# A change to a kernel

A Trainium2 kernel in Tile. Each change is traced through the code before it is run; then its result is given, and at the end why.

## The inputs

From the reference program:

~~~python
kernel_name = 'mk_decoder_preln_d2_seqx_r4_07c152'
~~~

The reference program's inputs, by name, type and shape:

~~~text
x: float32 [8, 512, 256]
ctx_1024: float32 [8, 512, 256]
mask_Bx1xSxS2_ik1: int32 [8, 1, 512, 512]
mask_BxS2_bk0: bool [8, 512]
L0_attn_Wq: float32 [256, 256]
L0_attn_Wk: float32 [256, 256]
L0_attn_Wv: float32 [256, 256]
L0_attn_gamma: float32 [1]
L0_xattn_adj: float32 [512, 512]
L0_xattn_Wq: float32 [256, 256]
L0_xattn_bq: float32 [256]
L0_xattn_Wk: float32 [256, 256]
L0_xattn_bk: float32 [256]
L0_xattn_Wv: float32 [256, 256]
L0_xattn_bv: float32 [256]
L0_xattn_Wo: float32 [256, 256]
L0_xattn_bo: float32 [256]
L0_ffn_wqkv: float32 [2, 256, 1536]
L0_ffn_q_scale: float32 [2, 64]
L0_ffn_k_scale: float32 [2, 64]
L0_ffn_wo: float32 [2, 512, 256]
L0_ffn_ln_g: float32 [2, 256]
L0_ffn_ln_b: float32 [2, 256]
L0_ffn_w1: float32 [2, 256, 1364]
L0_ffn_b1: float32 [2, 1364]
L0_ffn_w2: float32 [2, 682, 256]
L0_ffn_b2: float32 [2, 256]
L1_attn_wq: float32 [256, 256]
L1_attn_bq: float32 [256]
L1_attn_wk: float32 [256, 256]
L1_attn_bk: float32 [256]
L1_attn_wv: float32 [256, 256]
L1_attn_bv: float32 [256]
L1_attn_wo: float32 [256, 256]
L1_attn_bo: float32 [256]
L1_xattn_ln_gamma: float32 [256]
L1_xattn_ln_beta: float32 [256]
L1_xattn_Wq: float32 [256, 512]
L1_xattn_Wkv: float32 [256, 1024]
L1_xattn_Wout: float32 [512, 256]
L1_ffn_router_w: float32 [256, 8]
L1_ffn_w1: float32 [8, 256, 1024]
L1_ffn_w2: float32 [8, 1024, 256]
~~~

## The kernel

This version passes the check below. Parts that the changes do not touch are left out, as marked.

~~~python
import heapq
import itertools
from contextlib import ExitStack, contextmanager, nullcontext
import numpy as np
import concourse.bass as bass
import concourse.tile as tile
from concourse import bass_isa, mybir
from concourse.masks import make_identity
F32 = mybir.dt.float32
F32R = mybir.dt.float32r
BF16 = mybir.dt.bfloat16
I32 = mybir.dt.int32
# ... lines 13 to 18 left out
DRAM = bass.MemoryType.DRAM
P = 128
B, S, C = 8, 512, 256
NST = S // P
NT = B * NST
# ... lines 24 to 34 left out
class Decoder:
    def __init__(self, ctx, tc, t):
        self.tc, self.nc, self.t = tc, tc.nc, t
        nc = self.nc
        self.const = ctx.enter_context(tc.tile_pool(name="const", bufs=1))
        self.wpool = ctx.enter_context(tc.tile_pool(name="weights", bufs=2))
        self.psum = None
        self.dram = ctx.enter_context(tc.tile_pool(name="dram", bufs=1, space=DRAM))
# ... lines 43 to 55 left out
    def alloc(self, pool, shape, dtype, tag, bufs=None):
        self.n_names += 1
        return pool.tile(shape, dtype, tag=tag, name=f"{tag}_{self.n_names}", bufs=bufs)
    @contextmanager
    def banks(self, name="psum", bufs=2):
        with self.tc.tile_pool(name=name, bufs=bufs, space=PSUM, reuse_waits="tile") as self.psum:
# ... lines 62 to 79 left out
        ps = self.bank(tag)
# ... lines 81 to 118 left out
    def transposed_rows(self, pool, rows, tag, bufs=2):
# ... lines 120 to 186 left out
        ps = self.transpose4([o[:, i * P : (i + 1) * P] for i in range(n // P)], "pj")
# ... lines 188 to 194 left out
    def stage_self_attention(self, w):
        nc = self.nc
        wq, wk, wv = w
        with self.tc.tile_pool(name="sa", bufs=2) as pool:
# ... lines 199 to 201 left out
            for b in range(B):
                xn = self.alloc(pool, [P, NST, C], F32, "sa_xn")
# ... lines 204 to 258 left out
    def stage_cross_attention(self, w):
        nc, t = self.nc, self.t
        wq, wk, wv, wo = w
        with self.tc.tile_pool(name="xa", bufs=2) as pool:
# ... lines 263 to 271 left out
            for b in range(B):
# ... lines 273 to 276 left out
                mask = self.alloc(pool, [P, NST, S], I32, "xa_mask")
# ... lines 278 to 281 left out
                xn = self.alloc(pool, [P, NST, C], F32, "xa_xn", bufs=1)
# ... lines 283 to 358 left out
    def stage_local_transformer(self, w_attn, prefetch):
        nc, t = self.nc, self.t
        with self.tc.tile_pool(name="lt", bufs=1) as outer:
            y = self.alloc(outer, [P, NT, C], F32, "lt_y")
            with self.tc.tile_pool(name="lt0", bufs=1) as pool:
# ... lines 364 to 372 left out
    def local_attention(self, l, y, w):
        nc, t = self.nc, self.t
        wqkv, wo = w
        with self.tc.tile_pool(name="la", bufs=1) as pool:
            mask = self.alloc(pool, [P, 2 * P], F32, "la_mask")
# ... lines 378 to 484 left out
    def local_ffn(self, l, y, w, last):
        nc, t = self.nc, self.t
        w1, w2 = w
        with self.tc.tile_pool(name="lf", bufs=2, reuse_waits="tile") as pool:
# ... lines 489 to 591 left out
    def stage_quantized_attention(self, w):
        nc, t = self.nc, self.t
        with self.tc.tile_pool(name="qa", bufs=1) as pool:
# ... lines 595 to 603 left out
            with self.tc.tile_pool(name="qa1", bufs=2) as tmp:
# ... lines 605 to 675 left out
            with self.tc.tile_pool(name="qa2", bufs=2) as tmp:
# ... lines 677 to 688 left out
            with self.tc.tile_pool(name="qa3", bufs=1) as tmp:
# ... lines 690 to 698 left out
            with self.tc.tile_pool(name="qa4", bufs=2) as tmp:
# ... lines 700 to 711 left out
            with self.tc.tile_pool(name="qa5", bufs=2) as tmp:
# ... lines 713 to 750 left out
        ps = self.transpose4([xi[:, :P], xi[:, P:]])
# ... lines 752 to 850 left out
    def stage_media_attention(self, w, out):
        nc, t = self.nc, self.t
        wq, wkv, wo = w
        with self.tc.tile_pool(name="ma", bufs=2) as pool:
            gb = self.alloc(pool, [P, 4], F32, "ma_gb", bufs=1)
            nc.sync.dma_start(gb, t["e_ln"])
            xn = self.alloc(pool, [P, NT, C], F32, "ma_xn", bufs=1)
# ... lines 858 to 861 left out
            for b in range(B):
# ... lines 863 to 867 left out
                nc.sync.dma_start(keys, t["e_mask"][b : b + 1, :].broadcast_to([P, S]))
                bias = self.alloc(pool, [P, S], F32, "ma_bias")
                nc.vector.tensor_scalar(bias, keys, 0.0, BIG, ALU.is_equal, ALU.mult)
                for i in range(NST):
                    self.normalize(xn[:, b * NST + i, :], xn[:, b * NST + i, :], stats, b * NST + i)
                xnT = self.alloc(pool, [P, 2, S], F32, "ma_xnT")
                for c in range(2):
                    ps = self.transpose4([xn[:, b * NST + i, c * P : (c + 1) * P] for i in range(NST)])
# ... lines 876 to 905 left out
    def media_items(self, pool, b, i, qT, kT, v, bias, wo):
# ... lines 907 to 909 left out
        def item(h):
# ... lines 911 to 920 left out
            return dict(
                score=score, nk=S, bias=bias, sum=sums[:, h : h + 1],
# ... lines 923 to 936 left out
    def clear_slots(self):
        self.slots = self.alloc(self.dram, [2 * NEXP * CAP, C], F32, "slots")
        self.results = self.alloc(self.dram, [NEXP * CAP, C], F32, "results")
        with self.tc.tile_pool(name="zero", bufs=1) as pool:
# ... lines 941 to 946 left out
    def stage_moe(self, w, out):
        nc, t = self.nc, self.t
        with self.tc.tile_pool(name="moe", bufs=2) as pool:
# ... lines 950 to 952 left out
            with self.tc.tile_pool(name="route", bufs=2) as tmp:
# ... lines 954 to 969 left out
    def route(self, pool, slot_in, slot_out, weight):
        nc, t = self.nc, self.t
        def flat(tag):
            return self.alloc(pool, [P, NT], F32, tag, bufs=1)
# ... lines 974 to 978 left out
        xn = self.alloc(pool, [P, NT, C], F32, "moe_xn", bufs=1)
        logits = per_expert("moe_logits")
        for b in range(B):
            for i in range(NST):
                self.normalize(xn[:, b * NST + i, :], self.x[:, b * NST + i, :], stats, b * NST + i)
            xnT = self.transposed_rows(pool, xn[:, b * NST : (b + 1) * NST, :], "moe_xnT")
# ... lines 985 to 994 left out
        top, gate = flat("moe_top"), flat("moe_gate")
        nc.vector.tensor_reduce(top, logits, AX.X, ALU.max)
        top_bc = top.unsqueeze(2).broadcast_to([P, NT, NEXP])
        ex, hot = per_expert("moe_ex"), per_expert("moe_hot")
        nc.vector.tensor_tensor(ex, logits, top_bc, ALU.subtract)
        nc.scalar.activation(ex, ex, AF.Exp)
        nc.vector.tensor_reduce(gate, ex, AX.X, ALU.add)
# ... lines 1002 to 1006 left out
        which = flat("moe_which")
# ... lines 1008 to 1010 left out
        nc.vector.tensor_tensor(hot, e8, which.unsqueeze(2).broadcast_to([P, NT, NEXP]), ALU.is_equal)
# ... lines 1012 to 1026 left out
        step = 1
        while step < NT:
            nxt = self.alloc(pool, [P, NT, NEXP], F32, "moe_scan2")
            nc.vector.tensor_copy(nxt[:, :step, :], scan[:, :step, :])
            nc.vector.tensor_tensor(nxt[:, step:, :], scan[:, step:, :], scan[:, : NT - step, :], ALU.add)
            scan, step = nxt, step * 2
# ... lines 1033 to 1037 left out
        pos, keep, base = flat("moe_pos"), flat("moe_keep"), flat("moe_base")
        nc.vector.tensor_reduce(pos, place, AX.X, ALU.add)
        nc.vector.tensor_scalar(pos, pos, -1.0, None, ALU.add)
        nc.vector.tensor_scalar(keep, pos, float(CAP), None, ALU.is_lt)
        nc.vector.tensor_tensor(weight, gate, keep, ALU.mult)
# ... lines 1043 to 1046 left out
        spare = flat("moe_spare")
# ... lines 1048 to 1051 left out
        nc.vector.tensor_tensor(base, base, keep, ALU.mult)
        nc.vector.tensor_tensor(base, base, spare, ALU.add)
        nc.vector.tensor_copy(slot_in, base)
        for i in range(NT):
            nc.gpsimd.indirect_dma_start(
                self.slots, bass.IndirectOffsetOnAxis(ap=slot_in[:, i : i + 1], axis=0), xn[:, i, :], None
# ... lines 1058 to 1086 left out
class FastDecoder(Decoder):
# ... lines 1088 to 1092 left out
    AT_ONCE = 10**5
    NOWHERE = 8192.0
    def __init__(self, ctx, tc, t):
        super().__init__(ctx, tc, t)
        self.sums = self.alloc(self.dram, [self.N_SUMS, 4, S], F32, "sums")
        self.invs = self.alloc(self.dram, [self.N_SUMS, 4, S], F32, "invs")
# ... lines 1099 to 1107 left out
    def stage_self_attention(self, w, ahead):
        nc = self.nc
        wk, wq, wv = w
        self.ok = self.alloc(self.const, [P, 1], F32, "g_ok")
        nc.vector.memset(self.ok, 1.0)
        with self.tc.tile_pool(reuse_waits="tile", name="sa", bufs=2) as pool, self.tc.tile_pool(
            reuse_waits="tile", name="sps", bufs=2, space=PSUM
        ) as psum:
            gamma = self.alloc(pool, [P, 1], F32, "gamma", bufs=1)
            nc.sync.dma_start(gamma, self.t["a_gamma"].broadcast_to([P, 1]))
# ... lines 1118 to 1138 left out
            def norm(b):
# ... lines 1140 to 1142 left out
                d["xn"] = self.alloc(pool, [P, NST, C], F32, "sa_xn", bufs=3)
                for i in range(NST):
                    self.normalize(d["xn"][:, i, :], x[:, i, :], stats, i)
            def turn(b):
                d = held[b]
                d["xnT"] = self.alloc(pool, [P, 2, S], F32, "sa_xnT")
                for c in range(2):
                    ps = bank("pj")
                    for i in range(NST):
                        nc.tensor.transpose(
                            ps[:, i * P : (i + 1) * P], d["xn"][:, i, c * P : (c + 1) * P], self.ident
# ... lines 1154 to 1165 left out
            def project(b):
                d = held[b]
                d["u"] = self.alloc(pool, [P, 2, S], F32, "sa_u")
                for c in range(2):
                    ps = bank("pj")
                    for k in range(2):
                        nc.tensor.matmul(
                            ps, wu[:, k, c * P : (c + 1) * P], d["xnT"][:, k, :], start=(k == 0), stop=(k == 1)
                        )
                    self.evac(d["u"][:, c, :], ps)
# ... lines 1176 to 1186 left out
            def weigh(b):
                d = held[b]
                for j in range(NST):
# ... lines 1190 to 1200 left out
                    nc.vector.scalar_tensor_tensor(o, ps[:, :C], scale, d["xn"][:, j, :], ALU.mult, ALU.add)
# ... lines 1202 to 1208 left out
            self.x_ln = [self.alloc(self.const, [P, NT], F32, "x_ln_" + n) for n in ("mean", "rstd")]
# ... lines 1210 to 1213 left out
            project(0)
            values(0)
            for b in range(B):
                scores(b)
                if b + 1 < B:
                    turn(b + 1)
                    project(b + 1)
                    values(b + 1)
                weigh(b)
                if b + 2 < B:
# ... lines 1224 to 1231 stand in the diff
            nc.vector.tensor_scalar(ok, inv, 1.0 / self.SHIFTED_MAX, 1.0 / self.SHIFTED_MIN, ALU.max, ALU.min)
            nc.vector.tensor_tensor(ok, ok, inv, ALU.is_equal)
            least = self.alloc(pool, [P, 1], F32, "sa_least", bufs=1)
            nc.vector.tensor_reduce(least, ok, AX.X, ALU.min)
            nc.vector.tensor_tensor(self.ok, self.ok, least, ALU.min)
    def reserve(self, pool, *tiles):
        for tag, shape, bufs in tiles:
            self.alloc(pool, shape, F32, tag, bufs=bufs)
    def newest(self, engine):
        return next(i for i in reversed(self.nc.cur_bb.bb.instructions) if i.engine == engine)
    def in_turn(self):
        return self.tc.issue_after(self.newest(mybir.EngineType.PE))
    def together(self, n):
        yield 0
        last = next(i for i in reversed(self.nc.cur_bb.bb.instructions) if i.engine == mybir.EngineType.PE)
        with self.tc.issue_after(last), self.tc.high_priority(self.AT_ONCE):
            yield from range(1, n)
    def rsqrt(self, pool, out, v, tag):
        nc = self.nc
        t = self.alloc(pool, [P, v.shape[1]], F32, tag)
        nc.vector.tensor_scalar(out.bitcast(I32), v.bitcast(I32), -0.5, float(0x5F3759DF), ALU.mult, ALU.add)
# ... lines 1253 to 1256 left out
    def ln_pieces(self, pool, rows, out, tag):
# ... lines 1258 to 1267 left out
        def guess():
            nc.vector.tensor_copy(mean, mv[:, :, 0])
            nc.vector.tensor_scalar(var, mv[:, :, 1], EPS, None, ALU.add)
            nc.vector.tensor_scalar(
                rstd.bitcast(I32), var.bitcast(I32), -0.5, float(0x5F3759DF), ALU.mult, ALU.add
# ... lines 1273 to 1287 left out
    def clear_slots(self):
        self.slots = self.alloc(self.dram, [NEXP * CAP, self.WIDE], F32, "slots")
        self.sent = []
    def rows_done(self, b):
        self.due.append(b)
        while self.due and self.keep:
            self.keep(self.due.pop(0))
    def stage_cross_attention(self, ahead):
# ... lines 1296 to 1301 stand in the diff
        later = Background()
        early = ExitStack()
        first = early.enter_context(self.tc.tile_pool(reuse_waits="tile", name="xa0", bufs=2, side="right"))
        pool = first
        qsc = self.alloc(pool, [P, 2], F32, "x_qsc", bufs=1)
        qb = self.alloc(pool, [P, 4], F32, "x_qb", bufs=1)
# ... lines 1308 to 1315 left out
        yield
# ... lines 1317 to 1329 left out
        for e in range(2):
            nc.vector.tensor_tensor(
                qb[:, 2 * e : 2 * e + 2], bq, qsc[:, e : e + 1].broadcast_to([P, 2]), ALU.mult
# ... lines 1333 to 1335 left out
        ps = self.pj()
        for k in range(2):
            nc.tensor.matmul(ps[:1, :C], bv[:, k : k + 1], wo[:, k, :], start=(k == 0), stop=(k == 1))
        nc.vector.tensor_tensor(row, ps[:1, :C], bo, ALU.add)
        ps = self.pj()
        nc.tensor.matmul(ps[:, :C], self.ones[:1, :], row, start=True, stop=True)
# ... lines 1342 to 1367 stand in the diff
        def prepare(b):
            d = held[b] = {"v": v_pad[b % 2]}
            own = (first, second)[b % 2]
            def load():
                d["ctxT"] = self.alloc(first, [P, 2, S], F32, "x_ctxT")
# ... lines 1373 to 1387 stand in the diff
            def turn(c):
                ps = self.pj()
                for i in range(NST):
                    nc.tensor.transpose(
                        ps[:, i * P : (i + 1) * P], d["xn"][:, i, c * P : (c + 1) * P], self.ident
                    )
                nc.scalar.copy(d["xnT"][:, c, :], ps)
            def project(wt, src, g):
                ps = self.pj()
                for k in range(2):
                    nc.tensor.matmul(
                        ps, wt[:, k, g * P : (g + 1) * P], src[:, k, :], start=(k == 0), stop=(k == 1)
                    )
                return ps
            def queries(g):
                ps = project(wq, d["xnT"], g)
# ... lines 1404 to 1408 left out
            def keys(g):
                ps = project(wk, d["ctxT"], g)
# ... lines 1411 to 1418 left out
                nc.scalar.copy(
                    d["v"][:, i, :, 1:17], ps[:, :C].rearrange("p (h d) -> p h d", d=16)
                )
            K = [lambda g=g: keys(g) for g in range(2)]
            V = [lambda i=i: values(i) for i in range(NST)]
            T = [lambda c=c: turn(c) for c in range(2)]
# ... lines 1425 to 1431 stand in the diff
            yield [V[1]]
            yield [T[0]]
            yield [T[1], V[2]]
# ... lines 1435 to 1442 stand in the diff
                thunk()
            yield
        yield Ahead.MAIN
        with self.tc.tile_pool(reuse_waits="tile", name="xa", bufs=2) as pool, self.tc.tile_pool(
            reuse_waits="tile", name="xps", bufs=1, space=PSUM
        ) as psum:
# ... lines 1449 to 1453 left out
            def paced(thunk):
                with self.tc.issue_after(marks[-2]):
                    thunk()
            def scores(n):
                b, rest = divmod(n, 16)
                G, kt = divmod(rest, 4)
# ... lines 1460 to 1464 left out
                for m in self.together(4):
                    r = (m + 2) % 4
                    rows = slice(32 * r, 32 * r + 32)
                    nc.tensor.matmul(
                        pair[r // 2][:, r % 2, :], d["k"][rows, g, kt * P : (kt + 1) * P], d["q"][rows, e, g, :],
                        start=True, stop=True,
                    )
            def soften(n):
                b, rest = divmod(n, 16)
                kt = rest % 4
                d = held[b]
                for p in range(2):
                    ex = self.alloc(pool, [P, 2, 512], F32, "x_e", bufs=6)
                    nc.scalar.activation(ex, d["e"][rest][p], AF.Exp)
                    nc.vector.tensor_tensor(
                        ex, ex, d["share"][:, kt, :].unsqueeze(1).broadcast_to([P, 2, 512]), ALU.mult
                    )
                    d["e"][rest][p] = ex
                marks.append(self.newest(mybir.EngineType.DVE))
            def weigh(n):
                b, rest = divmod(n, 16)
                G, kt = divmod(rest, 4)
                g, e = divmod(G, 2)
                d = held[b]
                if kt == 0:
                    d["po"] = self.alloc(psum, [P, 512], F32, "po")
                ex = d["e"].pop(rest)
                for m in self.together(4):
                    r = (m + 2) % 4
                    nc.tensor.matmul(
                        d["po"][32 * r : 32 * r + 32, :], d["v"][:, kt, 8 * g + 2 * r + e, :],
                        ex[r // 2][:, r % 2, :], start=(kt == 0), stop=(kt == 3),
                    )
                if kt == 3:
# ... lines 1499 to 1512 left out
                    def divide(rows):
                        for r in range(4):
                            nc.sync.dma_start(wide[at[r], :], rows[r : r + 1, :].broadcast_to([16, S]))
# ... lines 1516 to 1540 left out
            for i in range(n + 2):
# ... lines 1542 to 1554 left out
                if i == 1:
                    ahead.step()
                if i == n - 14:
                    early.close()
                if i >= n - 12:
                    ahead.step(3)
            ahead.step(100)
# ... lines 1562 to 1566 left out
    def local_attention(self, l, y, ahead):
        nc, t = self.nc, self.t
        wqkv, wo = self.load_local_attention(l)
        yield
# ... lines 1571 to 1573 left out
        first = early.enter_context(self.tc.tile_pool(reuse_waits="tile", name="la0", bufs=2, side=sides[0]))
        tab = {}
        for n in ("cos", "sin"):
            tab[n] = self.alloc(first, [P, NST, 2, 64], F32, "la_" + n, bufs=1)
            nc.sync.dma_start(tab[n], t["c_rope_" + n].rearrange("(i p) j d -> p i j d", p=P))
        scale = self.alloc(first, [P, 2, 64], F32, "la_scale", bufs=1)
        for j, n in ((0, "c_qs"), (1, "c_ks")):
            nc.sync.dma_start(scale[:, j, :], t[n][l : l + 1, :].broadcast_to([P, 64]))
# ... lines 1582 to 1587 left out
        def turn(b, k):
            d = held.setdefault(b, {})
            if k == 0:
                d["hT"] = self.alloc(first, [P, 2, S], F32, "la_hT", bufs=1)
                d["v"] = self.alloc((first, second)[b % 2], [P, NST, S], F32, f"la_v{b % 2}", bufs=1)
                d["qkT"] = self.alloc((first, second)[b % 2], [P, 8, S], F32, f"la_qkT{b % 2}", bufs=1)
# ... lines 1594 to 1604 left out
        def project(b, i, j):
            d = held[b]
            if j == 0:
                d["rows", i] = self.alloc(first, [P, 2 * S], F32, "la_qk", bufs=4)
                d["sq"] = self.alloc(first, [P, 2 * S], F32, "la_sq")
            ps = self.pj()
            for k in range(2):
                nc.tensor.matmul(
                    ps, d["hT"][:, k, i * P : (i + 1) * P], wqkv[:, k, j * S : (j + 1) * S],
                    start=(k == 0), stop=(k == 1),
                )
            if j == 2:
                nc.scalar.copy(d["v"][:, i, :], ps)
            else:
                nc.scalar.activation(d["sq"][:, j * S : (j + 1) * S], ps, AF.Square)
                nc.scalar.copy(d["rows", i][:, j * S : (j + 1) * S], ps)
            if j == 1:
                d["sq", i] = d["sq"]
        def square(b, i):
            d = held[b]
            if i % 2 == 0:
                d["ss"] = self.alloc(first, [P, 2, 16], F32, "la_ss")
# ... lines 1627 to 1629 left out
        def root(b):
            d = held[b]
            d["rn"] = self.alloc(first, [P, 2, 16], F32, "la_rn")
            ss, rn = (x.rearrange("p i h -> p (i h)") for x in (d["ss"], d["rn"]))
            nc.vector.tensor_scalar(ss, ss, 1e-24, None, ALU.max)
            self.rsqrt(first, rn, ss, "la_rt")
        def rotate(b, i):
# ... lines 1637 to 1639 left out
            nc.vector.tensor_tensor(
                q3, q3, rn.unsqueeze(2).broadcast_to([P, 16, 64]), ALU.mult
            )
            q4 = qk.rearrange("p (j h d) -> p j h d", j=2, d=64)
            r = self.alloc(first, [P, 2 * S], F32, "la_r", bufs=1)
            r4 = r.rearrange("p (j h d) -> p j h d", j=2, d=64)
            cos = tab["cos"][:, i].unsqueeze(2).broadcast_to([P, 2, 8, 64])
            sin = tab["sin"][:, i].unsqueeze(2).broadcast_to([P, 2, 8, 64])
# ... lines 1648 to 1664 left out
        def prepare(b):
# ... lines 1666 to 1670 left out
            p, t, s, r = project, turn_heads, square, rotate
# ... lines 1672 to 1682 left out
        yield
        for thunks in prepare(0):
            for thunk in thunks:
                thunk()
                yield
        yield Ahead.MAIN
        with self.tc.tile_pool(
            reuse_waits="tile", name="la", bufs=2, side=sides[1]
        ) as pool, self.tc.tile_pool(reuse_waits="tile", name="lps", bufs=1, space=PSUM) as psum:
# ... lines 1692 to 1694 left out
            if l:
                self.reserve(psum, ("sc", two, 2), ("pj", one, 2), ("po", one, 1), ("sum", one, 1))
            else:
                self.reserve(psum, ("sum", one, 1), ("po", one, 1), ("sc", two, 2), ("pj", one, 2))
            mask = self.alloc(pool, [P, NST, P], F32, "la_mask", bufs=1)
            nc.gpsimd.memset(mask, 0.0)
            for j in range(NST):
                sign = -1 if j % 2 else 1
                nc.gpsimd.affine_select(
                    out=mask[:, j, :], in_=mask[:, j, :], pattern=[[sign, P]], compare_op=ALU.is_ge,
                    fill=BIG, base=0, channel_multiplier=-sign,
                )
            mask = mask.rearrange("p j k -> p (j k)")
            def scores(n):
# ... lines 1709 to 1721 left out
                for half, ps in enumerate(both):
                    n_cols = 384 if half else 512
                    ex = self.alloc(pool, [P, 2, 512], F32, "la_e", bufs=6)
                    with self.tc.high_priority(self.AT_ONCE):
                        nc.vector.tensor_tensor(
                            ex[:, :, :n_cols], ps[:, :, :n_cols],
                            mask[:, :n_cols].unsqueeze(1).broadcast_to([P, 2, n_cols]), ALU.add,
                        )
                    nc.scalar.activation(ex[:, :, :n_cols], ex[:, :, :n_cols], AF.Exp, scale=-1.0)
                    d["e", 2 * c + half] = ex
            def over_keys(out, lhsT, ex, half, jj):
                j = 2 * half + jj
                to = min((j + 2) * P, S)
                nc.tensor.matmul(
                    out[:, j * P : to], lhsT(j), ex[:, jj * 256 : jj * 256 + to - j * P],
                    start=(j == 0), stop=(j == 3), skip_group_check=True,
                )
            def weigh(n):
# ... lines 1740 to 1753 left out
                ps = self.alloc(psum, [P, 512], F32, "sum")
# ... lines 1755 to 1770 left out
            def project_out(b, i):
# ... lines 1772 to 1778 left out
                with self.tc.high_priority(self.AT_ONCE):
                    nc.vector.tensor_tensor(yt, yt, ps[:, :C], ALU.add)
            n = 8 * B
            ahead.step()
            for pair in range(0, n + 2, 2):
# ... lines 1784 to 1789 left out
                for i in (pair, pair + 1):
# ... lines 1791 to 1799 left out
                    if i > n - 6:
                        with self.in_turn():
                            ahead.step()
            ahead.step(100)
            later.drain()
    def local_ffn(self, l, y, ahead):
# ... lines 1806 to 1809 left out
        with self.tc.tile_pool(
            name="lf", bufs=2, reuse_waits="tile", side="left" if last else "right"
        ) as pool:
# ... lines 1813 to 1850 left out
            def scales(b):
                mv, before, own, next_ = held[b]["mv"], befores[b % 2], owns[b % 2], nexts[b % 2]
# ... lines 1853 to 1928 left out
            yield
            halves(0)
            yield
            scales(0)
            yield
            normal(0)
            yield
            turned(0)
            for f in range(NHC):
                yield
                chunk(0, f, lambda tag: self.pj())
            yield Ahead.MAIN
            with self.banks():
# ... lines 1942 to 1944 left out
                if last:
                    self.integers = ExitStack()
                    self.qpool = self.integers.enter_context(
                        self.tc.tile_pool(reuse_waits="tile", name="qw", bufs=1, side="right")
# ... lines 1949 to 1951 left out
                ahead.step()
                for b in range(B):
                    for f in range(NHC):
# ... lines 1955 to 1959 left out
                        if b >= B - 2:
                            ahead.step(2)
# ... lines 1962 to 1981 left out
                ahead.step(100)
    LOW = 2.0**22
    def integer_weights(self, pool, w):
# ... lines 1985 to 2016 left out
        with self.tc.tile_pool(reuse_waits="tile", name="qw0", bufs=2) as tmp:
            bias = self.alloc(tmp, [P, 4 * C], F32, "qw_bias", bufs=1)
            for j, n in enumerate(("d_bq", "d_bk", "d_bv", "d_bo")):
                nc.sync.dma_start(bias[:, j * C : (j + 1) * C], t[n].broadcast_to([P, C]))
# ... lines 2021 to 2049 left out
    def bias_parts(self, out, rb, inv, tag):
        nc, part = self.nc, self.ident[:, :3]
        n = rb.shape[1]
        with self.tc.tile_pool(reuse_waits="tile", name=tag, bufs=1) as tmp:
# ... lines 2054 to 2068 left out
    def stage_quantized_attention(self, w):
# ... lines 2070 to 2072 left out
        with tc.tile_pool(reuse_waits="tile", name="qa", bufs=1) as pool:
# ... lines 2074 to 2086 left out
            with tc.tile_pool(reuse_waits="tile", name="qa1", bufs=2) as tmp, tc.tile_pool(
                reuse_waits="tile", name="qp1", bufs=1, space=PSUM
            ) as psum:
                part = self.alloc(tmp, [P, B, 6], F32, "qa_part", bufs=1)
                self.kv = self.alloc(self.dram, [B, 2, P, NST * S], F32, "kv")
# ... lines 2092 to 2107 left out
                def rows(i):
                    ps = [self.alloc(psum, [P, B, P], BF16, "tr", bufs=2) for c in range(2)]
                    for half in range(2):
                        xn = self.alloc(tmp, [P, 4, C], F32, "qa_f", bufs=3)
                        xi = self.alloc(tmp, [P, 4, C], BF16, "qa_xi")
                        for j in range(4):
# ... lines 2114 to 2116 left out
                            eng.tensor_scalar(
                                xn[:, j, :], x_by_st[:, i, b], mean[:, i : i + 1], rstd[:, i : i + 1],
                                ALU.subtract, ALU.mult,
                            )
                        nc.vector.tensor_scalar(xn, xn, xs_inv, MAGIC, ALU.mult, ALU.add)
                        nc.scalar.activation(xi, xn, AF.Identity, bias=magic[:, 1:2])
# ... lines 2123 to 2184 left out
                def value_rows(i, half):
# ... lines 2186 to 2198 left out
                    nc.vector.tensor_tensor(
                        f, ps.rearrange("p a (b c) -> p (a b) c", c=C),
                        vrow.unsqueeze(1).broadcast_to([P, 4, C]), ALU.mult,
# ... lines 2202 to 2214 left out
            with tc.tile_pool(reuse_waits="tile", name="qa2", bufs=1) as tmp, tc.tile_pool(
                reuse_waits="tile", name="qp2", bufs=2, space=PSUM
            ) as psum:
                low = self.alloc(tmp, [P, 16, 4, B], BF16, "qa_low")
                nc.vector.tensor_scalar(
                    low, q["at"].unsqueeze(1).unsqueeze(3).broadcast_to([P, 16, 4, B]), -1.0, self.LOW,
# ... lines 2221 to 2249 left out
            with tc.tile_pool(reuse_waits="tile", name="qa3", bufs=2) as tmp, tc.tile_pool(
                reuse_waits="tile", name="qp3", bufs=4, space=PSUM
            ) as psum:
                ptop = self.integer_softmax(tmp, aw, qs, atop)
                room = self.alloc(pool, [P, 8, 2, S], F32, "qa_big")
                for _ in self.keys_values(tmp, psum, range(1, 6), room, "kv", 4):
                    pass
                ctx6 = self.context(room[:, 5], 6)
                groups = [(ctx6, 6, j, g) for j in range(2) for g in range(NST)]
                def project(tmp, psum, tag, count=1):
# ... lines 2260 to 2266 stand in the diff
                nc.vector.tensor_scalar(pr, pr, 127.0, None, ALU.mult)
            m_ = room.rearrange("p n a s -> p n (a s)").rearrange("p n (m c) -> p n m c", c=C)
            stay = ExitStack()
            late = stay.enter_context(tc.tile_pool(reuse_waits="tile", name="qx", bufs=1))
            ctx7 = self.context(self.alloc(late, [P, 2, S], F32, "qa_ctx"), 7)
# ... lines 2272 to 2275 left out
            with tc.tile_pool(reuse_waits="tile", name="qa4", bufs=2) as tmp, tc.tile_pool(
                reuse_waits="tile", name="qp4", bufs=1, space=PSUM
            ) as psum:
# ... lines 2279 to 2303 left out
                def weigh(n):
                    pT = held.pop(n)
# ... lines 2306 to 2323 left out
                for n in range(9):
# ... lines 2325 to 2329 left out
                    if n % 4 != 3:
                        project(tmp, psum, "tr")
                project(tmp, psum, "tr", 2)
# ... lines 2333 to 2344 left out
            with tc.tile_pool(reuse_waits="tile", name="qa5", bufs=2) as tmp, tc.tile_pool(
                reuse_waits="tile", name="qp5", bufs=1, space=PSUM
            ) as psum:
                orow = self.alloc(tmp, [P, C], F32, "qa_orow_s", bufs=1)
                for n in range(0, 8, 2):
# ... lines 2350 to 2366 left out
                    if n == 2:
                        self.bias_parts(brow, q["rb"][:, 3 * C :], osc_inv, "qa_b")
                        nc.vector.tensor_scalar(orow, q["wsc"][:, C:], osc, None, ALU.mult)
                for b in range(B):
                    ps = self.alloc(psum, [P, NST, C], F32, "pj", bufs=2)
                    for st in range(NST):
                        for c in range(2):
                            nc.tensor.matmul(
                                ps[:, st], mT[:, c, st, b], wT[:, c, 3 * C :], start=(c == 0), stop=False
                            )
# ... lines 2377 to 2387 stand in the diff
        self.w_media = super().load_media_attention()
        return self.w_media
    def context(self, out, b):
        self.nc.sync.dma_start(
            out, self.t["ctxT"].rearrange("(k p) n -> p k n", p=P)[:, :, b * S : (b + 1) * S]
        )
        return out
    def keys_values_group(self, pool, psum, ctxT, b, j, g, tag, bufs):
        nc, wkv = self.nc, self.w_media[1]
        ps = self.alloc(psum, [P, 1, S], F32, tag, bufs=bufs)
# ... lines 2398 to 2404 left out
        nc.sync.dma_start(self.kv[b, j][:, g * S : (g + 1) * S], o.rearrange("p a n -> p (a n)"))
    def keys_values(self, pool, psum, rows, room, tag, bufs, outs=None):
# ... lines 2407 to 2416 left out
        for i, b in enumerate(rows):
# ... lines 2418 to 2421 left out
            for j in range(2):
                for g in range(0, NST, n):
# ... lines 2424 to 2438 left out
                    nc.sync.dma_start(
                        self.kv[b, j][:, g * S : (g + n) * S], o.rearrange("p a n -> p (a n)")
                    )
                    yield
    def integer_softmax(self, pool, aw, qs, tops):
# ... lines 2444 to 2455 left out
        for i in range(4):
# ... lines 2457 to 2459 left out
            rows_bc = rows.unsqueeze(2).broadcast_to([P, n, B])
            e = self.alloc(pool, [P, n * B], F32, "is_e")
            f = self.alloc(pool, [P, n * B], F32, "is_f")
            pw = f.bitcast(I32)
# ... lines 2464 to 2487 left out
    def stage_media_attention(self, w, out):
# ... lines 2489 to 2491 left out
        with self.tc.tile_pool(reuse_waits="tile", name="ma", bufs=2) as pool, self.tc.tile_pool(
            reuse_waits="tile", name="mps", bufs=1, space=PSUM
        ) as psum:
# ... lines 2495 to 2502 left out
            def prepare(b):
                d = held[b] = {}
                def load():
                    d["k"] = self.alloc(pool, [P, 4, S], F32, "ma_kT")
                    d["v"] = self.alloc(pool, [P, NST, S], F32, "ma_v")
                    for j, n in enumerate("kv"):
                        nc.sync.dma_start(d[n].rearrange("p a n -> p (a n)"), self.kv[b, j])
                    stats = self.media_stats.pop(b, None) or self.twice_normal(pool, b)
                    d["xn"] = self.alloc(pool, [P, NST, C], F32, "ma_xn", bufs=1)
                    for i in range(NST):
                        self.normalize(d["xn"][:, i, :], self.x[:, b * NST + i, :], stats, i)
                    d["xnT"] = self.alloc(pool, [P, 2, S], F32, "ma_xnT")
                    d["q"] = self.alloc(pool, [P, 4, S], F32, "ma_qT")
                def turn(c):
                    ps = self.alloc(psum, [P, 512], F32, "pj", bufs=2)
                    for i in range(NST):
                        nc.tensor.transpose(
                            ps[:, i * P : (i + 1) * P], d["xn"][:, i, c * P : (c + 1) * P], self.ident
# ... lines 2521 to 2524 left out
                def project(out, wt, src, g):
                    ps = self.alloc(psum, [P, 512], F32, "pj", bufs=2)
                    for k in range(2):
                        nc.tensor.matmul(
                            ps, wt[:, k, g * P : (g + 1) * P], src[:, k, :], start=(k == 0), stop=(k == 1)
                        )
                    self.evac(out[:, g, :], ps)
                yield load
                for c in range(2):
                    yield lambda c=c: turn(c)
                for g in range(4):
                    yield lambda g=g: project(d["q"], wq, d["xnT"], g)
            def scores(n):
# ... lines 2538 to 2540 left out
                both = [self.alloc(psum, [P, 2, 512], F32, "sc", bufs=2) for kt in kts]
                for m in self.together(4):
                    kt, r = kts[m // 2], m % 2
                    rows = slice(64 * r, 64 * r + 64)
                    nc.tensor.matmul(
                        both[m // 2][:, r, :], d["k"][rows, c, kt * P : (kt + 1) * P], d["q"][rows, c, :],
                        start=True, stop=True,
                    )
                for kt, ps in zip(kts, both):
                    ex = d[4 * c + kt] = self.alloc(pool, [P, 2, 512], F32, "ma_e", bufs=4)
# ... lines 2551 to 2561 stand in the diff
                d = held[b]
                if kts[0] == 0:
                    d["po"] = self.alloc(psum, [P, 512], F32, "po")
                exs = [d.pop(4 * c + kt) for kt in kts]
                for m in self.together(4):
                    kt, r = kts[m // 2], m % 2
                    nc.tensor.matmul(
                        d["po"][64 * r : 64 * r + 64, :],
                        d["v"][:, kt, 128 * c + 64 * r : 128 * c + 64 * r + 64], exs[m // 2][:, r, :],
                        start=(kt == 0), stop=(kt == 3),
# ... lines 2572 to 2584 left out
                ps = self.alloc(psum, [P, 512], F32, "sum")
                for r in self.together(4):
                    nc.tensor.matmul(
                        ps[32 * r : 32 * r + 32, :], self.ones[:, :32], d["sum", c - 1 + r // 2][:, r % 2, :],
# ... lines 2589 to 2600 left out
            def spread_sums(d, c):
                ps = self.alloc(psum, [P, 512], F32, "sum")
                for r in self.together(2):
                    nc.tensor.matmul(
                        ps[64 * r : 64 * r + 64, :], self.ones[:, :64], d["sum", c][:, r, :],
# ... lines 2606 to 2648 left out
    def twice_normal(self, pool, b, kept=None):
        nc = self.nc
        mean, rstd, var = self.ln_stats(
            pool, lambda i: [self.x[:, b * NST + i, :]], NST, "ma_ln", with_var=True
        )
        var2 = self.alloc(pool, [P, NST], F32, "ma_var2")
        rstd2 = self.alloc(pool, [P, NST], F32, "ma_rstd2")
        nc.vector.tensor_tensor(var2, var, rstd, ALU.mult)
        nc.vector.tensor_tensor(var2, var2, rstd, ALU.mult)
        nc.vector.tensor_scalar(var2, var2, EPS, None, ALU.add)
        self.rsqrt(pool, rstd2, var2, "ma_t2")
        if kept is None:
            kept = [mean, rstd2]
        else:
            kept = [self.alloc(kept, [P, NST], F32, f"ma_s{b}_{j}", bufs=1) for j in range(2)]
            nc.vector.tensor_copy(kept[0], mean)
        nc.vector.tensor_tensor(kept[1], rstd2, rstd, ALU.mult)
        return kept
    def routing(self, pool, psum, later, out):
# ... lines 2668 to 2681 left out
        def route(b):
            d = {}
            x = self.x[:, b * NST : (b + 1) * NST, :]
            def flat(tag):
                return self.alloc(pool, [P, NST], F32, "mo_" + tag, bufs=1)
# ... lines 2687 to 2720 left out
            def choose():
                gate = d["rows"][:, :, 2 * C]
                top, which = flat("top"), d.setdefault("which", flat("which"))
                ex, hot = d["logits"], d.setdefault("hot", per_expert("hot"))
                nc.vector.tensor_reduce(top, d["logits"], AX.X, ALU.max)
                wide = top.unsqueeze(2).broadcast_to([P, NST, NEXP])
                nc.vector.tensor_tensor(hot, d["logits"], wide, ALU.is_equal)
                nc.vector.tensor_tensor(ex, ex, wide, ALU.subtract)
                nc.scalar.activation(ex, ex, AF.Exp)
                nc.vector.tensor_tensor(hot, hot, e8, ALU.mult)
                nc.vector.tensor_reduce(which, hot, AX.X, ALU.min)
                nc.vector.tensor_tensor(
                    hot, e8, which.unsqueeze(2).broadcast_to([P, NST, NEXP]), ALU.is_equal
                )
                nc.vector.tensor_reduce(top, ex, AX.X, ALU.add)
# ... lines 2736 to 2742 left out
            def place():
# ... lines 2744 to 2758 left out
                pos, keep, slot = flat("pos"), flat("keep"), flat("slot")
                nc.vector.tensor_reduce(pos, at, AX.X, ALU.add)
                nc.vector.tensor_scalar(keep, pos, float(CAP), None, ALU.is_le)
# ... lines 2762 to 2765 left out
                nc.vector.tensor_tensor(slot, slot, keep, ALU.mult)
# ... lines 2767 to 2795 left out
    def stage_moe(self, w, out):
        nc = self.nc
        with self.tc.tile_pool(reuse_waits="tile", name="moe", bufs=2) as pool, self.tc.tile_pool(
# ... lines 2799 to 2873 left out
    def times_rows(self, pool, out, o, rows, later):
# ... lines 2875 to 2877 left out
        for r in range(n):
            part = slice(r * P // n, (r + 1) * P // n)
            nc.sync.dma_start(wide[part, :], rows[r : r + 1, :].broadcast_to([P // n, S]))
        later.add(2, lambda: nc.gpsimd.tensor_tensor(out, o, wide, ALU.mult))
    def guard(self, pool, psum):
# ... lines 2883 to 2885 left out
        self.bad = self.alloc(self.const, [1, 1], I32, "g_bad")
# ... lines 2887 to 2896 left out
        ps = self.alloc(psum, [P, 512], F32, "tr")
# ... lines 2898 to 2901 left out
class Ahead:
# ... lines 2903 to 2905 left out
    def step(self, n=1):
        while n and not self.at_main:
            self.at_main = next(self.gen) is self.MAIN
            n -= 1
    def run(self):
        self.step(10**6)
        assert next(self.gen, None) is None
class Background:
# ... lines 2914 to 2918 left out
    def tick(self, most):
        while most and self.heap and self.heap[0][0] <= self.now:
# ... lines 2921 to 3084 left out
~~~

## The check

Each version is built for the chip and then run in the instruction-level simulator with its race detector on. The run must end, and the outputs must be finite and agree with the reference within bounds. A version can fail by a data race, a semaphore race, a deadlock, NaN or inf, wrong values, a read of memory that it has not written, or a refusal by the build. The simulator fills memory that was never written with NaN and refuses most reads of bytes that still belong to an earlier tile. Tile gives a tile its slot at its first write; tiles of one tag take their slots in the order in which the code first writes them, while other ready work may be reordered; a deadlock over slots is found when the kernel is built.

## Change 1, to the kernel above

~~~diff
--- before.py
+++ after.py
@@ -1224,8 +1224,8 @@
                     norm(b + 2)
                 if b > 0:
                     means(b - 1)
-                    ahead.step(4)
                     self.rows_done(b - 1)
+                    ahead.step(3)
             means(B - 1)
             self.rows_done(B - 1)
             ok = self.alloc(pool, [P, NT], F32, "sa_ok", bufs=1)
@@ -1296,6 +1296,7 @@
         nc, t = self.nc, self.t
         self.due, self.keep = [], None
         xn_kept = self.alloc(self.dram, [B, P, NST * C], F32, "xn_kept")
+        tables = self.alloc(self.dram, [B, P, NST * S], F32, "x_tables")
         wq, wk, wv, wo = self.load_cross_attention()
         self.away = self.alloc(self.dram, [B, P, NST, C], F32, "away")
         yield
@@ -1342,26 +1343,26 @@
         nc.vector.tensor_copy(bias, ps[:, :C])
         yield
         held = {}
+        def flat(x):
+            return x.rearrange("p a n -> p (a n)")
         def keep(b):
+            share = self.alloc(first, [P, NST, S], F32, "x_tab" if b % 2 else "x_share0", bufs=1)
+            mask = share.bitcast(I32)
+            nc.sync.dma_start(mask, t["x_maskT"][b].rearrange("(k p) q -> p k q", p=P))
             x = self.x[:, b * NST : (b + 1) * NST, :]
-            xn = self.alloc(first, [P, NST, C], F32, "x_xn", bufs=2)
+            xn = self.alloc(first, [P, NST, C], F32, "x_xn", bufs=1)
             for i in range(NST):
                 self.normalize(xn[:, i, :], x[:, i, :], self.x_ln, b * NST + i)
-            nc.sync.dma_start(xn_kept[b], xn.rearrange("p a n -> p (a n)"))
+            nc.sync.dma_start(xn_kept[b], flat(xn))
             nc.gpsimd.tensor_tensor(x, x, bias.unsqueeze(1).broadcast_to([P, NST, C]), ALU.add)
-        self.keep = keep
-        tables = self.alloc(self.dram, [B, P, NST * S], F32, "x_tables")
-        for b in range(B):
-            share = self.alloc(first, [P, NST, S], F32, "x_share", bufs=2)
-            mask = share.bitcast(I32)
-            nc.sync.dma_start(mask, t["x_maskT"][b].rearrange("(k p) q -> p k q", p=P))
             for k in range(NST):
                 nc.vector.scalar_tensor_tensor(
                     share[:, k, :], mask[:, k, :], 0.0, adj[:, k, :], ALU.not_equal, ALU.mult
                 )
-            nc.sync.dma_start(tables[b], share.rearrange("p a n -> p (a n)"))
-            if b % 2:
-                yield
+            nc.sync.dma_start(tables[b], flat(share))
+        self.keep = keep
+        while self.due:
+            keep(self.due.pop(0))
         empty = self.alloc(pool, [P, self.WIDE], F32, "x_empty", bufs=1)
         nc.gpsimd.memset(empty, 0.0)
         nc.gpsimd.memset(empty[:, self.WIDE - 1 :], self.NOWHERE)
@@ -1373,15 +1374,16 @@
                 nc.sync.dma_start(
                     d["ctxT"], t["ctxT"].rearrange("(k p) n -> p k n", p=P)[:, :, b * S : (b + 1) * S]
                 )
-                d["share"] = self.alloc(first, [P, NST, S], F32, "x_share", bufs=2)
-                nc.sync.dma_start(d["share"].rearrange("p a n -> p (a n)"), tables[b])
                 nc.sync.dma_start(
                     self.slots[b * CAP : (b + 1) * CAP, :].rearrange("(p r) c -> p r c", p=P),
                     empty.unsqueeze(1).broadcast_to([P, CAP // P, self.WIDE]),
                 )
+            def share():
+                d["share"] = self.alloc(own, [P, NST, S], F32, f"x_share{b % 2}", bufs=1)
+                nc.sync.dma_start(flat(d["share"]), tables[b])
             def rows():
-                d["xn"] = self.alloc(first, [P, NST, C], F32, "x_xn", bufs=2)
-                nc.sync.dma_start(d["xn"].rearrange("p a n -> p (a n)"), xn_kept[b])
+                d["xn"] = self.alloc(first, [P, NST, C], F32, "x_xn", bufs=1)
+                nc.sync.dma_start(flat(d["xn"]), xn_kept[b])
                 d["xnT"] = self.alloc(first, [P, 2, S], F32, "x_xnT", bufs=1)
                 d["q"] = self.alloc(own, [P, 2, 2, S], F32, f"x_q{b % 2}", bufs=1)
                 d["k"] = self.alloc(own, [P, 2, S], F32, f"x_k{b % 2}", bufs=1)
@@ -1425,7 +1427,7 @@
             Q = [lambda g=g: queries(g) for g in range(2)]
             yield [load, rows]
             yield []
-            yield [K[0]]
+            yield [K[0], share]
             yield []
             yield [K[1]]
             yield [V[0]]
@@ -1435,8 +1437,6 @@
             yield [Q[0]]
             yield [Q[1]]
             yield [V[3]]
-            yield []
-            yield []
         second = None
         for group in prepare(0):
             for thunk in group:
@@ -2260,7 +2260,7 @@
                     for group in groups[:count]:
                         self.keys_values_group(tmp, psum, *group, tag, 4)
                     del groups[:count]
-                project(tmp, psum, "kv", 5)
+                project(tmp, psum, "kv", 3)
                 ps_, _ = self.scaled(pool, ptop, 1.0 / 128.0 / 127.0, "qa_ps")
                 pr = one("qa_pr")
                 nc.vector.reciprocal(pr, ptop)
@@ -2377,11 +2377,14 @@
                         nc.tensor.matmul(ps[:, st], ones[:, :P], brow, start=False, stop=True)
                     project(tmp, psum, "tr")
                     o = self.alloc(tmp, [P, NST, C], F32, "qa_o")
-                    nc.vector.tensor_tensor(o, ps, orow.unsqueeze(1).broadcast_to([P, NST, C]), ALU.mult)
                     x = self.x[:, b * NST : (b + 1) * NST, :]
-                    (nc.gpsimd if b in (2, 4, 6) else nc.vector).tensor_tensor(x, x, o, ALU.add)
+                    with self.tc.issue_after(ahead) if b else nullcontext():
+                        nc.vector.tensor_tensor(o, ps, orow.unsqueeze(1).broadcast_to([P, NST, C]), ALU.mult)
+                        (nc.gpsimd if b in (2, 4, 6) else nc.vector).tensor_tensor(x, x, o, ALU.add)
                     if b == 0:
-                        self.media_stats = {b: self.twice_normal(tmp, b, self.const)}
+                        with self.tc.high_priority(self.AT_ONCE):
+                            self.media_stats = {b: self.twice_normal(tmp, b, self.const)}
+                        ahead = self.newest(mybir.EngineType.DVE)
             stay.close()
         self.integers.close()
     def load_media_attention(self):
@@ -2551,11 +2554,10 @@
                     nc.scalar.activation(
                         ex, ps, AF.Exp, bias=bias[:, b * NST + kt : b * NST + kt + 1], scale=0.125
                     )
-                    if kt == 0:
+                    if kt == 1:
                         d["sum", c] = self.alloc(pool, [P, 2, 512], F32, "ma_esum", bufs=3)
-                        nc.gpsimd.tensor_copy(d["sum", c], ex)
-                    else:
-                        nc.vector.tensor_tensor(d["sum", c], d["sum", c], ex, ALU.add)
+                    if kt:
+                        nc.vector.tensor_tensor(d["sum", c], d[4 * c] if kt == 1 else d["sum", c], ex, ALU.add)
             def weigh(n):
                 b, rest = divmod(n, 8)
                 c, kts = rest // 2, (2 * (rest % 2), 2 * (rest % 2) + 1)
~~~

### Trace

1. The diff, hunk by hunk.
 - Self-attention loop: `self.rows_done(b - 1)` now precedes `ahead.step(3)` (was step(4), then rows_done).
 - `tables` (DRAM) is allocated earlier.
 - `keep(b)` now also builds the mask table, in tag `x_tab` (odd b) or `x_share0` (even b), bufs=1. `x_xn` goes from 2 bufs to 1. The separate table loop and its four yields go; `while self.due` drains pending rows.
 - `prepare`: the table load becomes `share()`, in pool `own`, tag `x_share{b%2}`, bufs=1, placed beside `K[0]`; two empty groups go.
 - Quantized stage: the first `project` takes 3 groups, not 5.
 - Output projection: `issue_after(ahead)` for b>0, `high_priority` around `twice_normal`.
 - Media scores: the sum over kt starts at kt==1 from `d[4 * c]`, without the gpsimd copy.

2. Does `self.due` exist at the first `rows_done(0)` (b=1)? It is set by the generator's first segment, `self.due, self.keep = [], None`. That needs an `ahead.step` before b=1. Lines 1210 to 1213 sit just before `project(0)` and are left out. The other stages print `ahead.step()` before their loops, but here no printed line decides it. It remains an open risk.

3. Step counts, supposing one earlier step. Printed yields: after `self.away`, after the early loads, after the bias, 12 groups, then MAIN: 16. Supply is 1 + 7*3 = 22, and `Ahead.step` stops at MAIN. The old count was 3+4+14+1 = 22 against 29. There is slack of 6 for hidden yields.

4. Is `xn_kept[0]` written before `rows()` of prepare(0)? At b=1, `due` becomes [0] before step(3). The segment after the bias yield sets `self.keep`, runs `keep(0)`, and only then starts `prepare(0)`. So `nc.sync.dma_start(xn_kept[b], flat(xn))` and the tables[0] store are traced before their readers, and Tile adds those waits. `means(b - 1)` still precedes `rows_done(b - 1)`, so `x_ln` is ready for each keep. At the end, rows_done(7) gives keep(7), before prepare(7).

5. Does `x_xn` with one slot lock up? First-write order: keep(0), rows(0), keep(1), ..., keep(7), rows(1). keep(1) must wait until rows(0)'s tile is released by T[1] of b=0, which is traced about b=4. T reads only `d["xn"]`, the identity, and a pj bank. The pj tiles before it belong to self-attention, to the bias and to K and V; none reads anything from keep(1). So T proceeds, the slot frees, and keep(1) follows. No edge goes back.

6. Does `x_share0` lock up? Order: keep(0), share(0), keep(2), keep(4), keep(6), share(2). share(0) is traced at about b=2, before keep(2) at b=3. Its readers are soften(0..15) in the main part: `d["share"][:, kt, :]`. So the mask DMA of keep(2) waits for soften(15). Would any of soften(0..15) need keep(2)? It needs exp of scores(0..15), hence q, k of b=0, x_e slots that weigh frees, hence v of b=0, and xa and xps space after self-attention closes. keep(2) touches x rows of b=2, `x_xn`, tables[2] and xn_kept[2]. Its `x_xn` part does not use the share tile, so `x_xn` keeps turning; `x_tab` of b=1,3,5,7 is its own tag. prepare(1) reads tables[1], from `x_tab`, into second's `x_share1`. share(2) is traced only while b=1 is in progress, after keep(6). The ring therefore has no back edge. The table of b=2 merely comes late.

7. Could an ordering edge close that ring? `paced` uses `marks[-2]`, and the printed marks come from soften; the initial marks are left out. At the end of self-attention the newest DVE instructions are the `self.ok` reductions, not keep(2). `together` and `in_turn` refer to the PE, which keep does not use in its printed lines. Closed for what is printed.

8. In-place table: `mask = share.bitcast(I32)` gets the DMA, then each k reads mask and adj and writes share at the same elements, as in the removed loop. adj is made in left-out lines before the bias yield.

9. Pool closing: `early.close()` at i = 128 - 14 = 114. Even with the two-step lag suggested by `n + 2`, soften(111), the last reader of first's share(6), would be traced at 113, before the close.

10. Space: first loses 4 KiB of `x_xn` and holds two 8 KiB tables as before; second gains 8 KiB. Net growth is 4 KiB per partition, and the total cannot be formed from the printed lines.

11. project 3 instead of 5: `ctx6` lies in `room[:, 5]`, and `m_` views the same room. Could weigh overwrite it before groups 3 to 7 read it? Groups go at n=0,1,2,4,5, so group 7 is read at n=5. `for n in range(9)` over eight items implies weigh(n-1) at trip n. If weigh(n) fills `m_[:, n]`, room row 5 is written at n=6, after the read; the store target is left out. The margin is one trip, and the WAR wait is Tile's. Count: 3 + 7 + 2 + 8 = 20, at least the 16 groups if ctx7 adds eight; short slices are harmless.

12. Output hunk: `with A if b else nullcontext()` evaluates `ahead` only for b>0, after b=0 has assigned it. The edge goes from the o and x operations of b≥1 to the last `twice_normal` multiply, which depends only on x of b=0. The psum pj tile of b=1 waits longer, but b=0's o is not held. No cycle. `nullcontext` is imported, and the gpsimd add touches only SBUF.

13. Media sum: one scores call covers kts (0,1) or (2,3). At kt=1, `d[4 * c]` was set in the preceding trip and is popped only by weigh. sum = e0 + e1, then + e2, + e3, with equal shapes and dtype, on VectorE from SBUF. The Trainium skill lets VectorE read two SBUF tensors; both start at partition 0, so the quadrant hazard does not arise. The semaphore between consecutive dependent VectorE operations, which the skill says is needed, comes from Tile.

14. Weighing. The riskiest access is the `x_share0` slot shared by share(0) and keep(2), closed by soften(0..15) depending on nothing from keep(2). Next is room row 5, read one trip before its likely overwrite. Remaining doubts: the early `ahead.step`, 4 KiB of space, and weigh's target. No printed line yields a failure, so the forecast is a pass.

Verdict before the run: it passes the check (chance of passing: 71 in 100).

### Result

The version passed the check. It also gave the right result on a Trainium2 chip.

## Why change 1 passed

A near version produced NaN or inf:

~~~text
NonfiniteError: xn_kept_8_86 has 131072 nan elements, 100%
~~~

From that version to this one:

~~~diff
--- before.py
+++ after.py
@@ -1225,6 +1225,6 @@
                 if b > 0:
                     means(b - 1)
+                    self.rows_done(b - 1)
                     ahead.step(3)
-                    self.rows_done(b - 1)
             means(B - 1)
             self.rows_done(B - 1)
~~~

The fragile place is the self-attention loop, where tracing order decides whether `keep(0)` or the first `rows()` comes first. `rows()` loads `xn_kept[b]`; the only printed writer is `keep`. In this version `self.rows_done(b - 1)` precedes `ahead.step(3)`. At b=1 batch 0 is therefore already in `self.due` when the generator resumes past the bias yield, and `while self.due` runs `keep(0)` before `prepare(0)` issues `[load, rows]`. Tile then sees a write followed by a read of the same DRAM and adds the wait.

The near version has the two lines the other way round. The printed yields put `[load, rows]` of batch 0 in the generator's fourth segment: with one earlier step, in a left-out line, the three steps at b=1 reach it. `self.due` is still empty there, the drain does nothing, and the load of `xn_kept[0]` is traced before any store.

The message fits: 131072 is 128 x 4 x 256, exactly one batch slice of `xn_kept`, and 100% of it is NaN, the simulator's fill for unwritten memory. That the slice is batch 0 is likely; the message does not say. Tile follows traced order, so a load traced before its store does not wait for that store.

The trace in hindsight. Step 4 decided it: "due becomes [0] before step(3)" is exactly the order the near version reverses, although step 14 ranked the `x_share0` slot higher. Two side remarks are false, without effect on the verdict. Step 12 gives the `issue_after` edge to all the o and x operations of b≥1, but it goes only to instructions on the engine of `ahead`, VectorE, so the gpsimd adds of b = 2, 4 and 6 get none and follow only through `o`. Step 2 says that the other stages print `ahead.step()` before their loops, but cross-attention prints its first one inside the loop, at `if i == 1:`. The counts hold: 16 yields now, 22 before, 22 and 29 steps supplied, 4 KiB net growth, 20 group slots for 16 groups. Steps 2, 3, 7, 9 and 11 rest partly on left-out lines: the early step, hidden yields, the first `marks`, the loop lag, and where `weigh` stores. The pass settles that `self.due` exists in time, that the pools fit, that the slot rings of steps 5 and 6 build, and that room row 5 is read in time. The near run agrees with the assumed early step.

To carry over. When a store and its load through a DRAM tile are traced from two interleaved places, a callback queue and a stepped generator, count the yields on the first trip and check that the store is traced before the load.
